# Hand-synchronised AdaLN block (biased attention plus 160-expert FFN): ordering of the FFN's small constant loads

A Trainium2 kernel in raw Bass, reviewed for correctness before it was run.

## The reference

~~~python
import numpy as np
import jax
import jax.numpy as jnp
def _softmax(x, axis=-1):
    return jax.nn.softmax(x, axis=axis)
def _gelu(x):
    return jax.nn.gelu(x, approximate=True)
def _silu(x):
    return jax.nn.silu(x)
def _sigmoid(x):
    return jax.nn.sigmoid(x)
def _layernorm(x, axis=-1, eps=1e-05):
    m = jnp.mean(x, axis=axis, keepdims=True)
    v = jnp.var(x, axis=axis, keepdims=True)
    return (x - m) / jnp.sqrt(v + eps)
def _scatter_add(tgt, idx, src, axis=0):
    return tgt.at[idx].add(src)
def _segment_sum(src, seg, n):
    return jax.ops.segment_sum(src, seg, n)
kernel_name = 'mk_adaln_d1_jaxref_r8_597daf'
def setup_inputs(seed: int=0):
    np.random.seed(seed)
    _w = jnp.asarray
    def _L0_attn_setup():
        import jax, jax.numpy as jnp
        import numpy as np
        import math
        NUM_BUCKETS = 32
        MAX_DISTANCE = 128
        N_HEAD = 16
        HEAD_DIM = 64
        HIDDEN = 128
        def _rel_buckets(S):
            half = NUM_BUCKETS // 2
            max_exact = half // 2
            coeff = (half - max_exact) / math.log(MAX_DISTANCE / max_exact)
            pos = jnp.arange(S, dtype=jnp.int32)
            rel = pos[None, :] - pos[:, None]
            arel = jnp.abs(rel)
            base = jnp.where(rel > 0, half, 0)
            distant = max_exact + (jnp.log(jnp.maximum(arel, 1).astype(jnp.float32) / max_exact) * coeff).astype(jnp.int32)
            distant = jnp.minimum(distant, half - 1)
            return base + jnp.where(arel < max_exact, arel, distant)
        key = jax.random.key(seed)
        k1, k2, k3, k4 = jax.random.split(key, 4)
        B, S = (2, 256)
        std = 1.0 / math.sqrt(HIDDEN)
        x = jax.random.normal(k1, (B, S, HIDDEN), dtype=jnp.float32)
        emb_weight = jax.random.normal(k2, (NUM_BUCKETS, N_HEAD), dtype=jnp.float32) * 0.5
        qkv_w = jax.random.normal(k3, (3 * N_HEAD * HEAD_DIM, HIDDEN), dtype=jnp.float32) * std
        o_w = jax.random.normal(k4, (HIDDEN, N_HEAD * HEAD_DIM), dtype=jnp.float32) * std
        return {'x': x, 'emb_weight': emb_weight, 'qkv_w': qkv_w, 'o_w': o_w}
    _L0_attn_in = _L0_attn_setup()
    def _L0_ffn_setup():
        import jax, jax.numpy as jnp
        import numpy as np
        NUM_EXPERTS = 160
        TOP_K = 8
        ROUTED_SCALE = 2.5
        HIDDEN = 128
        INTER = 64
        key = jax.random.key(seed)
        ks = jax.random.split(key, 7)
        B, S = (1, 256)
        return {'hidden_states': jax.random.normal(ks[0], (B, S, HIDDEN), dtype=jnp.float32), 'router_w': jax.random.normal(ks[1], (NUM_EXPERTS, HIDDEN), dtype=jnp.float32) * 0.02, 'expert_bias': jnp.zeros((NUM_EXPERTS,), dtype=jnp.float32), 'w_gate': jax.random.normal(ks[2], (NUM_EXPERTS, INTER, HIDDEN), dtype=jnp.float32) * 0.02, 'w_down': jax.random.normal(ks[3], (NUM_EXPERTS, HIDDEN, INTER), dtype=jnp.float32) * 0.02, 'w_gate_shared': jax.random.normal(ks[4], (INTER, HIDDEN), dtype=jnp.float32) * 0.02, 'w_down_shared': jax.random.normal(ks[5], (HIDDEN, INTER), dtype=jnp.float32) * 0.02}
    _L0_ffn_in = _L0_ffn_setup()
    _L0_c = _w((lambda *s: np.random.randn(*s).astype(np.float32) * 0.05)(4, 128))
    _L0_wmod = _w((lambda *s: np.random.randn(*s).astype(np.float32) * 0.05)(128, 6 * 128) * 128 ** (-0.5))
    _d = {'L0_attn_x': _L0_attn_in['x'], 'L0_attn_emb_weight': _L0_attn_in['emb_weight'], 'L0_attn_qkv_w': _L0_attn_in['qkv_w'], 'L0_attn_o_w': _L0_attn_in['o_w'], 'L0_ffn_router_w': _L0_ffn_in['router_w'], 'L0_ffn_expert_bias': _L0_ffn_in['expert_bias'], 'L0_ffn_w_gate': _L0_ffn_in['w_gate'], 'L0_ffn_w_down': _L0_ffn_in['w_down'], 'L0_ffn_w_gate_shared': _L0_ffn_in['w_gate_shared'], 'L0_ffn_w_down_shared': _L0_ffn_in['w_down_shared'], 'L0_c': _L0_c, 'L0_wmod': _L0_wmod}
    _x0 = _d['L0_attn_x']
    _d['L0_attn_x'] = jax.random.normal(jax.random.fold_in(jax.random.key(seed), 1), (4, 512, 128), dtype=_x0.dtype)
    del _x0
    return _d
def reference(L0_attn_x, L0_attn_emb_weight, L0_attn_qkv_w, L0_attn_o_w, L0_ffn_router_w, L0_ffn_expert_bias, L0_ffn_w_gate, L0_ffn_w_down, L0_ffn_w_gate_shared, L0_ffn_w_down_shared, L0_c, L0_wmod):
    def _L0_attn_ref(x, emb_weight, qkv_w, o_w):
        import jax, jax.numpy as jnp
        import numpy as np
        import math
        NUM_BUCKETS = 32
        MAX_DISTANCE = 128
        N_HEAD = 16
        HEAD_DIM = 64
        HIDDEN = 128
        def _rel_buckets(S):
            half = NUM_BUCKETS // 2
            max_exact = half // 2
            coeff = (half - max_exact) / math.log(MAX_DISTANCE / max_exact)
            pos = jnp.arange(S, dtype=jnp.int32)
            rel = pos[None, :] - pos[:, None]
            arel = jnp.abs(rel)
            base = jnp.where(rel > 0, half, 0)
            distant = max_exact + (jnp.log(jnp.maximum(arel, 1).astype(jnp.float32) / max_exact) * coeff).astype(jnp.int32)
            distant = jnp.minimum(distant, half - 1)
            return base + jnp.where(arel < max_exact, arel, distant)
        B, S, D = x.shape
        qkv = x @ qkv_w.T
        qkv = qkv.reshape(B, S, 3, N_HEAD, HEAD_DIM)
        q = qkv[:, :, 0].transpose(0, 2, 1, 3)
        k = qkv[:, :, 1].transpose(0, 2, 1, 3)
        v = qkv[:, :, 2].transpose(0, 2, 1, 3)
        bias = emb_weight[_rel_buckets(S)]
        bias = bias.transpose(2, 0, 1)[None]
        scale = HEAD_DIM ** (-0.5)
        scores = jnp.einsum('bhqd,bhkd->bhqk', q, k) * scale + bias
        attn = jax.nn.softmax(scores, axis=-1)
        a = jnp.einsum('bhqk,bhkd->bhqd', attn, v)
        a = a.transpose(0, 2, 1, 3).reshape(B, S, N_HEAD * HEAD_DIM)
        return a @ o_w.T
    def _L0_ffn_ref(hidden_states, router_w, expert_bias, w_gate, w_down, w_gate_shared, w_down_shared):
        import jax, jax.numpy as jnp
        import numpy as np
        NUM_EXPERTS = 160
        TOP_K = 8
        ROUTED_SCALE = 2.5
        HIDDEN = 128
        INTER = 64
        B, S, H = hidden_states.shape
        x = hidden_states.reshape(-1, H)
        T = x.shape[0]
        logits = x @ router_w.T + expert_bias[None, :]
        probs = jax.nn.sigmoid(logits)
        top_w, top_idx = jax.lax.top_k(probs, TOP_K)
        top_w = top_w / (jnp.sum(top_w, axis=-1, keepdims=True) + 1e-09)
        top_w = top_w * ROUTED_SCALE
        combine = jnp.zeros((T, NUM_EXPERTS), dtype=x.dtype)
        combine = combine.at[jnp.arange(T)[:, None], top_idx].set(top_w)
        h1 = jax.nn.silu(jnp.einsum('th,eih->eti', x, w_gate))
        h1w = h1 * combine.T[:, :, None]
        routed = jnp.einsum('eti,ehi->th', h1w, w_down)
        shared = jax.nn.silu(x @ w_gate_shared.T) @ w_down_shared.T
        return (routed + shared).reshape(B, S, H)
    x = L0_attn_x
    mod = (_silu(L0_c) @ L0_wmod).reshape(L0_c.shape[0], 6, 1, -1)
    sa, ca, ga, sb, cb, gb = (mod[:, 0], mod[:, 1], mod[:, 2], mod[:, 3], mod[:, 4], mod[:, 5])
    ga = (2 * (ga >= 0) - 1) * jnp.maximum(jnp.abs(ga), 0.25)
    gb = (2 * (gb >= 0) - 1) * jnp.maximum(jnp.abs(gb), 0.25)
    h = _layernorm(x, axis=-1) * (1 + ca) + sa
    x = x + ga * _L0_attn_ref(h, L0_attn_emb_weight, L0_attn_qkv_w, L0_attn_o_w)
    h = _layernorm(x, axis=-1) * (1 + cb) + sb
    x = x + gb * _L0_ffn_ref(h, L0_ffn_router_w, L0_ffn_expert_bias, L0_ffn_w_gate, L0_ffn_w_down, L0_ffn_w_gate_shared, L0_ffn_w_down_shared)
    return x
_drawn_inputs = setup_inputs
def setup_inputs(seed=0):
    import zlib
    import numpy as np
    out = dict(_drawn_inputs(seed))
    spreads = {'L0_ffn_expert_bias': (0.0, 0.8)}
    factors = {'L0_attn_emb_weight': 2.717,
     'L0_ffn_router_w': 8.0,
     'L0_ffn_w_gate': 8.0,
     'L0_ffn_w_down': 8.0,
     'L0_ffn_w_gate_shared': 8.0,
     'L0_ffn_w_down_shared': 8.0}
    for name, (base, spread) in spreads.items():
        noise = np.random.default_rng([zlib.crc32(name.encode()), seed]).standard_normal(out[name].shape)
        drawn = base * np.exp(spread * noise) if base else spread * noise
        out[name] = jnp.asarray(drawn.astype(out[name].dtype))
    for name, factor in factors.items():
        out[name] = (out[name] * factor).astype(out[name].dtype)
    return out
~~~

## The kernel before

This version failed with a semaphore race:

~~~text
SemaphoreRace: The program ends on core 0 but no engine of the core is ordered after these semaphore increments. Wait for each on core 0 before the program ends (a plain Pool drain also waits for Pool's own DMAs):
  semaphore $108 ld_small: SP (I-63) (incremented it to 64)
~~~

~~~python
import math
from contextlib import ExitStack
import numpy as np
import concourse.bass as bass
from concourse import mybir
from concourse.alu_op_type import AluOpType as ALU
F32 = mybir.dt.float32
F32R = mybir.dt.float32r
ACT = mybir.ActivationFunctionType
AX = mybir.AxisListType
P = 128
B, S, D = 4, 512, 128
H, HD = 16, 64
NBUCKET, MAXDIST = 32, 128
E, I, TOPK = 160, 64, 8
ROUTED = 2.5
LN_EPS, SUM_EPS = 1e-5, 1e-9
T = B * S
QT = S // P
NT = T // P
HPAIRS = H // 2
UNITS = 2 * QT
EPAIRS = E // 2
STRIP = 2 * S - P
QKV = 3 * H * HD
HIGH, LOW = 0, 1
PASSES = ((HIGH, HIGH), (HIGH, LOW), (LOW, HIGH))
BANK_PROJ, BANK_S, BANK_T, BANK_O, BANK_Y = 0, 2, 4, 6, 7
BANK_ACC, BANK_G, BANK_W = 0, 4, 6
ACT_COPIES = (1, 4, 6)
SLOT_QK, SLOT_R, SLOT_V, SLOT_Y = 0, 3, 4, 7
SLOTS_PV = (1, 2, 3, 5)
DEPTH = 4
def transpose_users():
    users = []
    for g in range(HPAIRS * UNITS):
        hp, u = divmod(g, UNITS)
        users.append(("T", g, "act" if u in ACT_COPIES else "dve"))
        if hp >= 1 and u == SLOT_R:
            users.append(("R", hp - 1, "act"))
    users.append(("R", HPAIRS - 1, "act"))
    count = {"act": 0, "dve": 0}
    table = {}
    for idx, (kind, n, engine) in enumerate(users):
        count[engine] += 1
        table[kind, n] = (idx, engine, count[engine])
    return users, table, count
def adaln_block(nc, x, emb, qkv_t, o_t, router_t, expert_bias, gate_t_in, down_t, gate_shared_t,
                down_shared_t, c_t, wmod, bucket_onehot, identity, out):
    users, user_of, copies = transpose_users()
    NU = len(users)
    NA, NV = copies["act"], copies["dve"]
    G = HPAIRS * UNITS
    bias_rows = nc.dram_tensor("bias_rows", [H, 2 * S], F32, kind="Internal").ap()
    comb_rows = nc.dram_tensor("comb_rows", [EPAIRS, 2, T], F32, kind="Internal").ap()
    ctx = ExitStack()
    with ctx:
        def sb(name, shape, dt=F32):
            return ctx.enter_context(nc.sbuf_tensor(name, shape, dt))
        def sem(name):
            return ctx.enter_context(nc.semaphore(name))
        ps = ctx.enter_context(nc.psum_tensor("ps", [P, 8, 512], F32))
        ident = sb("ident", [P, P])
        x_all = sb("x_all", [P, B, QT * D])
        wT = sb("wT", [P, 2, QKV], F32R)
        woT = sb("woT", [P, HPAIRS, D])
        hT = sb("hT", [P, B + 1, 2, S], F32R)
        hcur = sb("hcur", [P, 2, S], F32R)
        strips = sb("strips", [P, H * STRIP])
        PT = sb("PT", [P, 2, 2 * QT * S])
        work = PT[:, :, :].rearrange("p a n -> p (a n)")
        qkH = sb("qkH", [P, 2, S], F32R)
        qkL = sb("qkL", [P, 2, 2, S], F32R)
        stack = sb("stack", [P, 2, 2, 2, S], F32R)
        v_sb = sb("v_sb", [P, 2, QT, 4 * HD])
        s_sb = sb("s_sb", [P, 2, S])
        prob = sb("prob", [P, 4, S])
        r_sb = sb("r_sb", [P, S])
        oT = sb("oT", [P, 2, S])
        yT = r_sb
        nmax = sb("nmax", [P, 4])
        rsum = sb("rsum", [P, 2, UNITS])
        rinv = sb("rinv", [P, 2, UNITS])
        modT = sb("modT", [P, 6, B])
        gate_t = sb("gate_t", [P, 2, B])
        cT = sb("cT", [P, B])
        cS = sb("cS", [P, B])
        stats = sb("stats", [P, NT, 6])
        mv = sb("mv", [P, NT, 2])
        std = sb("std", [P, NT])
        rstd = sb("rstd", [P, NT])
        routerT = sb("routerT", [P, E])
        wgsT = sb("wgsT", [P, I])
        wdsT = sb("wdsT", [I, D])
        ebias = sb("ebias", [1, E])
        ones = sb("ones", [1, P])
        values = v_sb[:, :, :, :].rearrange("p a t n -> p (a t n)")
        qkv_in = work[:, 0:QKV]
        onehot = work[0:NBUCKET, 4096:5120]
        row_sb = work[0:H, 5120:6144]
        xn = work[:, 6144:8192].rearrange("p (n d) -> p n d", d=D)
        wmod_sb = strips[:, 0:6 * D]
        emb_sb = strips[0:NBUCKET, 6 * D:6 * D + H]
        strip3 = strips[:, :].rearrange("p (h n) -> p h n", h=H)
        h2 = work[:, 0:2048].rearrange("p (c s) -> p c s", c=B)
        xn2 = work[:, 2048:4096].rearrange("p (n d) -> p n d", d=D)
        probs = work[:, 4096:4096 + NT * E].rearrange("p (n e) -> p n e", e=E)
        top8 = work[:, 6656:6784].rearrange("p (n k) -> p n k", k=TOPK)
        rest = work[:, 6784:6784 + QT * E].rearrange("p (n e) -> p n e", e=E)
        comb = work[:, 7424:7424 + QT * E].rearrange("p (n e) -> p n e", e=E)
        tsum = sb("tsum", [P, 2, NT])
        cb = strips[:, 0:DEPTH * T].rearrange("p (r t) -> p r t", r=DEPTH)
        combT = strips[:, 8192:8192 + T]
        combT2 = strips[0:E - P, 10240:10240 + T]
        wg_in = strips[:, 12288:12288 + DEPTH * P].rearrange("p (r n) -> p r n", r=DEPTH)
        wdT = strips[:, 12800:12800 + DEPTH * P].rearrange("p (r n) -> p r n", r=DEPTH)
        wgT = wT[:, 0, 0:4 * P].rearrange("p (a m n) -> p a m n", a=2, m=2)
        silu = values[:, 0:2 * S].rearrange("p (a n) -> p a n", a=2)
        hw = prob
        ld = {n: sem("ld_" + n) for n in ("ident", "c", "wmod", "emb", "onehot", "x", "qkv", "ow", "small",
                                          "row", "strips", "hcur")}
        sil_done, mod_mm, mod_done = sem("sil_done"), sem("mod_mm"), sem("mod_done")
        row_mm, row_out = sem("row_mm"), sem("row_out")
        grp_mm, grp_high, grp_used = sem("grp_mm"), sem("grp_high"), sem("grp_used")
        var_done, std_done, xn_done, full_done = sem("var_done"), sem("std_done"), sem("xn_done"), sem("full_done")
        dve_step = sem("dve_step")
        const_done = sem("const_done")
        w_high, w_split = sem("w_high"), sem("w_split")
        s_qk, s_qkh, s_qkl = sem("qk_projected"), sem("qk_high"), sem("qk_low")
        s_stack = [sem("stack_even"), sem("stack_odd")]
        s_s, s_ttr, s_exp, s_t = sem("scores"), sem("biased"), sem("exped"), sem("transposed")
        s_ca, s_cd = sem("copied_by_act"), sem("copied_by_dve")
        s_v, s_vc, s_pv = sem("v_projected"), sem("v_copied"), sem("pv_done")
        s_rinv, s_o = sem("rinv_done"), sem("o_normed")
        s_ymm, s_yg, s_ytr, s_x2 = sem("y_added"), sem("y_gated"), sem("y_transposed"), sem("x_updated")
        s_lg, s_sig, s_comb, s_ctr, s_cev, s_cst = (sem("logits"), sem("sigmoid"), sem("combine"),
                                                    sem("comb_transposed"), sem("comb_copied"), sem("comb_stored"))
        s_sg, s_ss, s_sd = sem("shared_gate"), sem("shared_silu"), sem("shared_down")
        s_wg = [sem(f"gate_weights_loaded{r}") for r in range(DEPTH)]
        s_wd = [sem(f"down_weights_loaded{r}") for r in range(DEPTH)]
        s_cb = [sem(f"rows_loaded{r}") for r in range(DEPTH)]
        s_wh, s_w = sem("weights_high"), sem("weights_split")
        s_g, s_silu, s_mul, s_d = sem("gated"), sem("silu_done"), sem("weighted"), sem("down_done")
        s_z, s_ztr, s_fin, s_out = sem("z_done"), sem("z_transposed"), sem("final"), sem("stored")
        S_AHEAD, PV_AHEAD, O_AHEAD, X2_AHEAD = 1, 4, 1, 1
        W_AHEAD, MUL_AHEAD, D_AHEAD = DEPTH, 4 * DEPTH, 4 * DEPTH
        def copy_unit(copy, g, idx):
            hp, u = divmod(g, UNITS)
            head, qt = divmod(u, QT)
            dst = PT[:, hp % 2, head * QT * S:(head + 1) * QT * S].rearrange("p (k s) -> p k s", s=S)
            return copy(dst[:, :, qt * P:(qt + 1) * P], ps[:, BANK_T + idx % 2, :].rearrange("p (k s) -> p k s", s=P))
        apart = sem("apart")
        block = ctx.enter_context(nc.Block())
        @block.sync
        def _(sp):
            sp.dma_start(ident[:, :], identity).then_inc(ld["ident"], 16)
            sp.dma_start(cT[:, :], c_t).then_inc(ld["c"], 16)
            sp.dma_start(emb_sb, emb).then_inc(ld["emb"], 16)
            sp.dma_start(onehot, bucket_onehot).then_inc(ld["onehot"], 16)
            sp.dma_start(wmod_sb, wmod).then_inc(ld["wmod"], 16)
            sp.dma_start(x_all[:, :, :].rearrange("p b (t d) -> p b t d", d=D),
                         x.rearrange("b (t p) d -> p b t d", p=P)).then_inc(ld["x"], 16)
            sp.dma_start(qkv_in, qkv_t).then_inc(ld["qkv"], 16)
            sp.dma_start(woT[:, :, :], o_t.rearrange("(n p) d -> p n d", p=P)).then_inc(ld["ow"], 16)
            sp.dma_start(routerT[:, :], router_t).then_inc(ld["small"], 16)
            sp.dma_start(wgsT[:, :], gate_shared_t).then_inc(ld["small"], 16)
            sp.dma_start(wdsT[:, :], down_shared_t).then_inc(ld["small"], 16)
            sp.dma_start(ebias[0:1, :], expert_bias).then_inc(ld["small"], 16)
            sp.wait_ge(row_out, 2)
            sp.dma_start(bias_rows, row_sb).then_inc(ld["row"], 16)
            sp.wait_ge(ld["row"], 16)
            sp.wait_ge(mod_mm, 1)
            for k in range(4):
                n = H // 4
                src = bass.AP(bias_rows.tensor, k * n * 2 * S, [[1, P], [2 * S, n], [1, STRIP]])
                sp.dma_start(strip3[:, k * n:(k + 1) * n, :], src).then_inc(ld["strips"], 16)
            sp.wait_ge(grp_used, B)
            sp.dma_start(hcur[:, :, :].bitcast(F32), hT[:, 0, :, :].bitcast(F32)).then_inc(ld["hcur"], 16)
            def stack_pair(par, n):
                sp.wait_ge(s_qkh, n)
                sp.wait_ge(s_qkl, n)
                top, bot = slice(0, HD), slice(HD, P)
                for head, own, other in ((0, top, bot), (1, bot, top)):
                    for to, at in ((stack[own, par, head, :, :], qkH[own, :, :]),
                                   (stack[other, par, head, 0, :], qkL[own, par, 0, :]),
                                   (stack[other, par, head, 1, :], qkH[own, 1, :])):
                        sp.dma_start(to.bitcast(F32), at.bitcast(F32)).then_inc(s_stack[par], 16)
            stack_pair(0, 1)
            with sp.Fori(0, B) as b:
                for hp in range(HPAIRS):
                    sp.wait_ge(s_s, b * G + (UNITS * hp + S_AHEAD))
                    sp.sem_inc(apart, 1)
                    stack_pair((hp + 1) % 2, b * HPAIRS + (hp + 2))
                    if hp == HPAIRS - 2:
                        sp.wait_ge(s_v, b * (HPAIRS // 2) + HPAIRS // 2)
                        sp.sem_inc(apart, 1)
                        sp.dma_start(hcur[:, :, :].bitcast(F32), hT[:, bass.ds(b + 1, 1), :, :].rearrange(
                            "p o l s -> p (o l) s").bitcast(F32)).then_inc(ld["hcur"], 16)
            sp.wait_ge(s_cev, 2 * B)
            flat = comb_rows.rearrange("n two t -> (n two) t")
            sp.dma_start(flat[0:P, :], combT).then_inc(s_cst, 16)
            sp.dma_start(flat[P:E, :], combT2).then_inc(s_cst, 16)
            def load_pair(i, r):
                sp.wait_ge(s_w, i * DEPTH + (r + 1))
                sp.sem_inc(apart, 1)
                sp.dma_start(wg_in[:, r, :], gate_t_in[:, bass.ds(i * (DEPTH * P) + r * P, P)]).then_inc(s_wg[r], 16)
                sp.wait_ge(s_mul, i * (4 * DEPTH) + 4 * (r + 1))
                sp.wait_ge(s_d, i * (4 * DEPTH) + 4 * (r + 1))
                sp.sem_inc(apart, 1)
                sp.dma_start(wdT[:, r, :], down_t[bass.ds(i * (DEPTH * P) + r * P, P), :]).then_inc(s_wd[r], 16)
                for half in range(2):
                    row = comb_rows[bass.ds(i * DEPTH + r, 1), half, :]
                    sp.dma_start(cb[half * I:(half + 1) * I, r, :], row.broadcast_to([I, T])).then_inc(s_cb[r], 16)
            sp.wait_ge(s_cst, 32)
            with sp.Fori(0, EPAIRS // DEPTH) as i:
                for r in range(DEPTH):
                    load_pair(i, r)
            for b in range(B):
                sp.wait_ge(s_fin, b + 1)
                sp.dma_start(out[b].rearrange("(t p) d -> p t d", p=P),
                             x_all[:, b, :].rearrange("p (t d) -> p t d", d=D)).then_inc(s_out, 16)
            sp.wait_ge(s_out, 16 * B)
        @block.tensor
        def _(pe):
            pe.wait_ge(sil_done, 1)
            pe.wait_ge(ld["wmod"], 16)
            for j in range(6):
                last = nc.tensor.matmul(ps[:, BANK_O, j * B:(j + 1) * B], wmod_sb[:, j * D:(j + 1) * D], cS[:, :],
                                        start=True, stop=True)
            pe.wait_ge(ld["emb"], 16)
            pe.wait_ge(ld["onehot"], 16)
            for half in range(2):
                last2 = nc.tensor.matmul(ps[0:H, BANK_PROJ + half, :], emb_sb, onehot[:, half * 512:(half + 1) * 512],
                                         start=True, stop=True)
            last2.then_inc(mod_mm, 1)
            pe.wait_ge(ld["ident"], 16)
            for b in range(B):
                pe.wait_ge(xn_done, b + 1)
                for t in range(QT):
                    last = nc.tensor.transpose(ps[:, BANK_S + b, t * P:(t + 1) * P], xn[:, QT * b + t, :], ident[:, :])
                last.then_inc(grp_mm, 1)
            def project_qk(hp, h_wait):
                pe.wait_ge(ld["hcur"], h_wait)
                for part in range(2):
                    for n, (a, m) in enumerate(PASSES):
                        last = nc.tensor.matmul(ps[:, BANK_PROJ + part, :],
                                                wT[:, a, part * H * HD + hp * P:part * H * HD + (hp + 1) * P],
                                                hcur[:, m, :], start=n == 0, stop=n == 2)
                return last
            def scores(g):
                hp, u = divmod(g % G, UNITS)
                head, qt = divmod(u, QT)
                par = hp % 2
                own = slice(head * HD, (head + 1) * HD)
                nc.tensor.matmul(ps[:, BANK_S + g % 2, :], stack[:, par, head, 0, qt * P:(qt + 1) * P],
                                 stack[:, par, head, 1, :], start=True, stop=False)
                return nc.tensor.matmul(ps[:, BANK_S + g % 2, :], stack[own, par, head, 0, qt * P:(qt + 1) * P],
                                        qkL[own, par, 1, :], start=False, stop=True)
            pe.wait_ge(row_out, 2)
            pe.wait_ge(w_split, 6)
            project_qk(0, 16).then_inc(s_qk, 1)
            pe.wait_ge(s_stack[0], 96)
            pe.wait_ge(grp_used, B)
            for g in range(2):
                scores(g).then_inc(s_s, 1)
            pe.wait_ge(mod_done, 1)
            pe.wait_ge(ld["ow"], 16)
            nc.tensor.transpose(ps[:, BANK_O, 0:P], ident[:, :], ident[:, :]).then_inc(s_s, S_AHEAD)
            nc.tensor.transpose(ps[:, BANK_O, 0:P], ident[:, :], ident[:, :]).then_inc(s_pv, PV_AHEAD)
            with pe.Fori(0, B) as b:
                def bank_of(kind, n):
                    idx, _, _ = user_of[kind, n]
                    if idx >= 2:
                        _, engine, count = user_of[users[idx - 2][:2]]
                        pe.wait_ge(s_ca if engine == "act" else s_cd, b * (NA if engine == "act" else NV) + count)
                    return BANK_T + idx % 2
                def pv(hp, kb):
                    if kb == 0:
                        for engine, s, n in (("act", s_ca, NA), ("dve", s_cd, NV)):
                            done = max(user_of["T", UNITS * hp + u][2] for u in range(UNITS)
                                       if user_of["T", UNITS * hp + u][1] == engine)
                            pe.wait_ge(s, b * n + done)
                        pe.wait_ge(s_vc, b * (HPAIRS // 2) + (hp // 2 + 1))
                        if hp == 0:
                            pe.wait_ge(s_x2, b + X2_AHEAD)
                        else:
                            pe.wait_ge(s_o, b * HPAIRS + (hp + O_AHEAD))
                    for head in range(2):
                        last = nc.tensor.matmul(
                            ps[head * HD:(head + 1) * HD, BANK_O, :],
                            v_sb[:, (hp // 2) % 2, kb, (hp % 2) * P + head * HD:(hp % 2) * P + (head + 1) * HD],
                            PT[:, hp % 2, (head * QT + kb) * S:(head * QT + kb + 1) * S],
                            start=kb == 0, stop=kb == QT - 1, skip_group_check=True)
                    if kb == QT - 1:
                        last.then_inc(s_pv, 1)
                def spread_sums(hp):
                    pe.wait_ge(s_rinv, b * HPAIRS + (hp + 1))
                    bank = bank_of("R", hp)
                    for qt in range(QT):
                        for head in range(2):
                            unit = head * QT + qt
                            last = nc.tensor.matmul(ps[head * HD:(head + 1) * HD, bank, qt * P:(qt + 1) * P],
                                                    rinv[:, hp % 2, unit:unit + 1].broadcast_to([P, HD]), ident[:, :],
                                                    start=True, stop=True, skip_group_check=True)
                    last.then_inc(s_t, 1)
                def project_out(hp):
                    pe.wait_ge(s_o, b * HPAIRS + (hp + 1 + O_AHEAD))
                    nc.tensor.matmul(ps[:, BANK_Y, :], woT[:, hp, :], oT[:, hp % 2, :], start=hp == 0,
                                     stop=hp == HPAIRS - 1, skip_group_check=True).then_inc(s_ymm, 1)
                for g in range(G):
                    hp, u = divmod(g, UNITS)
                    pe.wait_ge(s_ttr, b * G + (g + 1))
                    if (g + 2) % UNITS == 0:
                        nxt = hp + 1
                        pe.wait_ge(s_stack[nxt % 2], b * (96 * HPAIRS // 2) + 96 * (nxt // 2 + 1))
                    scores(g + 2).then_inc(s_s, 1)
                    pe.wait_ge(s_exp, b * G + (g + 1))
                    bank = bank_of("T", g)
                    for kb in range(QT):
                        last = nc.tensor.transpose(ps[:, bank, kb * P:(kb + 1) * P], prob[:, g % 4, kb * P:(kb + 1) * P],
                                                   ident[:, :])
                    last.then_inc(s_t, 1)
                    if u == SLOT_QK:
                        pe.wait_ge(s_qkl, b * HPAIRS + (hp + 1))
                        if hp % 2 == 1:
                            pe.wait_ge(s_vc, b * (HPAIRS // 2) + (hp + 1) // 2)
                        project_qk((hp + 1) % HPAIRS, b * 16 + (16 if hp < HPAIRS - 1 else 32)).then_inc(s_qk, 1)
                    if hp >= 1 and u in SLOTS_PV:
                        pv(hp - 1, SLOTS_PV.index(u))
                    if hp >= 1 and u == SLOT_R:
                        spread_sums(hp - 1)
                    if hp % 2 == 0 and u == SLOT_V:
                        pe.wait_ge(s_qkl, b * HPAIRS + (hp + 2))
                        for t in range(QT):
                            for n, (a, m) in enumerate(PASSES):
                                last = nc.tensor.matmul(
                                    ps[:, BANK_PROJ + t // 2, (t % 2) * 256:(t % 2 + 1) * 256],
                                    hcur[:, a, t * P:(t + 1) * P],
                                    wT[:, m, 2 * H * HD + hp * P:2 * H * HD + (hp + 2) * P],
                                    start=n == 0, stop=n == 2)
                        last.then_inc(s_v, 1)
                    if hp >= 1 and u == SLOT_Y:
                        project_out(hp - 1)
                for kb in range(QT):
                    pv(HPAIRS - 1, kb)
                spread_sums(HPAIRS - 1)
                project_out(HPAIRS - 1)
                pe.wait_ge(s_yg, b + 1)
                for t in range(QT):
                    last = nc.tensor.transpose(ps[:, BANK_O, t * P:(t + 1) * P], yT[:, t * P:(t + 1) * P], ident[:, :])
                last.then_inc(s_ytr, 1)
            pe.wait_ge(s_ttr, B * G + 2)
            for b in range(B):
                pe.wait_ge(xn_done, B + b + 1)
                for t in range(QT):
                    last = nc.tensor.transpose(ps[:, BANK_S + b, t * P:(t + 1) * P], xn2[:, QT * b + t, :], ident[:, :])
                last.then_inc(grp_mm, 1)
            for n in range(NT):
                b = n // QT
                pe.wait_ge(full_done, B + b + 1)
                if n >= 2:
                    pe.wait_ge(s_sig, n - 1)
                nc.tensor.matmul(ps[:, BANK_O + n % 2, 0:E], h2[:, b, (n % QT) * P:(n % QT + 1) * P], routerT[:, :],
                                 start=True, stop=False)
                nc.tensor.matmul(ps[:, BANK_O + n % 2, 0:E], ones[0:1, :], ebias[0:1, :], start=False,
                                 stop=True).then_inc(s_lg, 1)
            for b in range(B):
                pe.wait_ge(s_comb, b + 1)
                pe.wait_ge(grp_used, 2 * B)
                if b >= 1:
                    pe.wait_ge(s_cev, 2 * b)
                for t in range(QT):
                    nc.tensor.transpose(ps[:, BANK_S, t * P:(t + 1) * P], comb[:, t, 0:P], ident[:, :])
                for t in range(QT):
                    last = nc.tensor.transpose(ps[0:E - P, BANK_S + 1, t * P:(t + 1) * P], comb[:, t, P:E], ident[:, :])
                last.then_inc(s_ctr, 1)
            for b in range(B):
                if b >= 2:
                    pe.wait_ge(s_ss, b - 1)
                nc.tensor.matmul(ps[0:I, BANK_G + b % 2, :], wgsT[:, :], h2[:, b, :], start=True,
                                 stop=True).then_inc(s_sg, 1)
            pe.wait_ge(s_cev, 2 * B)
            for b in range(B):
                pe.wait_ge(s_ss, b + 1)
                last = nc.tensor.matmul(ps[:, BANK_ACC + b, :], wdsT[:, :], hw[0:I, b, :], start=True, stop=False,
                                        skip_group_check=True)
            last.then_inc(s_sd, 1)
            nc.tensor.transpose(ps[:, BANK_W, 0:P], ident[:, :], ident[:, :]).then_inc(s_d, D_AHEAD)
            def down(k, last):
                k = k % (4 * DEPTH)
                chunk = k % 4
                return nc.tensor.matmul(ps[:, BANK_ACC + chunk, :], wdT[:, k // 4, :], hw[:, k % 4, :],
                                        start=False, stop=last, skip_group_check=True)
            def round_of(i, first, final):
                for k in range(4 * DEPTH):
                    r, chunk = divmod(k, 4)
                    if chunk == 0:
                        pe.wait_ge(s_w, i * DEPTH + (r + 1 + W_AHEAD))
                    if not (first and k < 2):
                        pe.wait_ge(s_silu, i * (4 * DEPTH) + (k - 1))
                    for n, (a, m) in enumerate(PASSES):
                        last = nc.tensor.matmul(ps[:, BANK_G + k % 2, :], wgT[:, r % 2, a, :], hT[:, chunk, m, :],
                                                start=n == 0, stop=n == 2)
                    last.then_inc(s_g, 1)
                    if not (first and k < 2):
                        pe.wait_ge(s_mul, i * (4 * DEPTH) + (k - 1 + MUL_AHEAD))
                        if chunk == 2:
                            pe.wait_ge(s_wd[r], i * 16 + 16)
                        down(k - 2, False).then_inc(s_d, 1)
            rounds = EPAIRS // DEPTH
            round_of(0, True, False)
            with pe.Fori(1, rounds - 1) as i:
                round_of(i, False, False)
            round_of(rounds - 1, False, True)
            for k in (2, 1):
                pe.wait_ge(s_mul, rounds * 4 * DEPTH - k + 1 + MUL_AHEAD)
                down(-k, True).then_inc(s_d, 1)
            for b in range(B):
                pe.wait_ge(s_z, b + 1)
                if b >= 2:
                    pe.wait_ge(s_fin, b - 1)
                for t in range(QT):
                    last = nc.tensor.transpose(ps[:, BANK_G + b % 2, t * P:(t + 1) * P], hw[:, b, t * P:(t + 1) * P],
                                               ident[:, :])
                last.then_inc(s_ztr, 1)
        @block.scalar
        def _(act):
            act.wait_ge(ld["c"], 16)
            nc.scalar.activation(cS[:, :], cT[:, :], ACT.Silu).then_inc(sil_done, 1)
            act.wait_ge(mod_mm, 1)
            for half in range(2):
                nc.scalar.copy(row_sb[:, half * 512:(half + 1) * 512], ps[0:H, BANK_PROJ + half, :]).then_inc(row_out, 1)
            act.wait_ge(ld["qkv"], 16)
            for k in range(6):
                nc.scalar.mul(wT[:, HIGH, k * 512:(k + 1) * 512], qkv_in[:, k * 512:(k + 1) * 512],
                              HD ** -0.5 if k < 2 else 1.0).then_inc(w_high, 1)
            act.wait_ge(var_done, 1)
            nc.scalar.activation(std[:, :], mv[:, :, 1], ACT.Sqrt).then_inc(std_done, 1)
            for b in range(B):
                act.wait_ge(full_done, b + 1)
                nc.scalar.copy(hT[:, b, HIGH, :], s_sb[:, b % 2, :]).then_inc(grp_high, 1)
            def qk_high(n, hs=None):
                act.wait_ge(s_qk, n)
                if hs is not None:
                    act.wait_ge(*hs)
                nc.scalar.copy(qkH[:, :, :], ps[:, BANK_PROJ:BANK_PROJ + 2, :]).then_inc(s_qkh, 1)
            def exponential(g, n):
                act.wait_ge(s_ttr, n)
                hp, u = divmod(g % G, UNITS)
                nc.scalar.activation(prob[:, g % 4, :], s_sb[:, g % 2, :], ACT.Exp, bias=nmax[:, g % 4:g % 4 + 1],
                                     scale=-1.0, accum_out=rsum[:, hp % 2, u:u + 1]).then_inc(s_exp, 1)
            qk_high(1)
            exponential(0, 1)
            exponential(1, 2)
            with act.Fori(0, B) as b:
                def copy_sums(hp):
                    idx, _, _ = user_of["R", hp]
                    act.wait_ge(s_t, b * NU + (idx + 1))
                    act.wait_ge(s_o, b * HPAIRS + (hp + O_AHEAD))
                    nc.scalar.copy(r_sb[:, :], ps[:, BANK_T + idx % 2, :]).then_inc(s_ca, 1)
                for g in range(G):
                    hp, u = divmod(g, UNITS)
                    exponential(g + 2, b * G + (g + 3))
                    if hp >= 1 and u == SLOT_R + 1:
                        copy_sums(hp - 1)
                    if u in ACT_COPIES:
                        idx, _, _ = user_of["T", g]
                        act.wait_ge(s_t, b * NU + (idx + 1))
                        if u == ACT_COPIES[0]:
                            act.wait_ge(s_pv, b * HPAIRS + (hp - 1 + PV_AHEAD))
                        copy_unit(nc.scalar.copy, g, idx).then_inc(s_ca, 1)
                    if u == SLOT_QK + 1:
                        qk_high(b * HPAIRS + (hp + 2),
                                (s_stack[hp % 2], b * (96 * HPAIRS // 2) + 96 * (hp // 2 + 1)))
                    if hp % 2 == 0 and u == SLOT_V + 1:
                        act.wait_ge(s_v, b * (HPAIRS // 2) + (hp // 2 + 1))
                        act.wait_ge(s_pv, b * HPAIRS + (hp - 2 + PV_AHEAD))
                        nc.scalar.copy(v_sb[:, (hp // 2) % 2, :, :].rearrange("p t n -> p (t n)"),
                                       ps[:, BANK_PROJ:BANK_PROJ + 2, :].rearrange("p k n -> p (k n)")).then_inc(s_vc, 1)
                copy_sums(HPAIRS - 1)
            act.wait_ge(var_done, 2)
            nc.scalar.activation(std[:, :], mv[:, :, 1], ACT.Sqrt).then_inc(std_done, 1)
            for b in range(B):
                act.wait_ge(full_done, B + b + 1)
                nc.scalar.copy(hT[:, b, HIGH, :], h2[:, b, :]).then_inc(grp_high, 1)
            for n in range(NT):
                act.wait_ge(s_lg, n + 1)
                nc.scalar.activation(probs[:, n, :], ps[:, BANK_O + n % 2, 0:E], ACT.Sigmoid).then_inc(s_sig, 1)
            for b in range(B):
                act.wait_ge(s_sg, b + 1)
                nc.scalar.activation(hw[0:I, b, :], ps[0:I, BANK_G + b % 2, :], ACT.Silu).then_inc(s_ss, 1)
            def weights_high(i, r):
                act.wait_ge(s_wg[r], i * 16 + 16)
                nc.scalar.copy(wgT[:, r % 2, HIGH, :], wg_in[:, r, :]).then_inc(s_wh, 1)
            weights_high(0, 0)
            def round_of(i, first, final):
                for k in range(4 * DEPTH):
                    r, chunk = divmod(k, 4)
                    act.wait_ge(s_g, i * (4 * DEPTH) + (k + 1))
                    if not (first and k < 2):
                        act.wait_ge(s_mul, i * (4 * DEPTH) + (k - 1 + MUL_AHEAD))
                    nc.scalar.activation(silu[:, k % 2, :], ps[:, BANK_G + k % 2, :], ACT.Silu).then_inc(s_silu, 1)
                    if chunk == 1 and not (final and r == DEPTH - 1):
                        weights_high(i + (r + 1) // DEPTH, (r + 1) % DEPTH)
            rounds = EPAIRS // DEPTH
            round_of(0, True, False)
            with act.Fori(1, rounds - 1) as i:
                round_of(i, False, False)
            round_of(rounds - 1, False, True)
        @block.vector
        def _(dve):
            steps = [0]
            def then(ins):
                steps[0] += 1
                ins.then_inc(dve_step, 1)
                dve.wait_ge(dve_step, steps[0])
            nc.vector.memset(ones[:, :], 1.0)
            nc.vector.memset(hT[:, B, :, :].bitcast(F32), 0.0).then_inc(const_done, 1)
            def layer_norm(which, dst):
                for n in range(NT):
                    last = nc.vector.bn_stats(stats[:, n, :], x_all[:, n // QT, (n % QT) * D:(n % QT + 1) * D])
                then(last)
                for n in range(NT):
                    last = nc.vector.bn_aggr(mv[:, n, :], stats[:, n, :])
                then(last)
                nc.vector.tensor_scalar_add(mv[:, :, 1], mv[:, :, 1], LN_EPS).then_inc(var_done, 1)
                dve.wait_ge(std_done, which + 1)
                then(nc.vector.reciprocal(rstd[:, :], std[:, :]))
                for n in range(NT):
                    last = nc.vector.tensor_scalar(dst[:, n, :], x_all[:, n // QT, (n % QT) * D:(n % QT + 1) * D],
                                                   mv[:, n, 0:1], rstd[:, n:n + 1], ALU.subtract, ALU.mult)
                    if n % QT == QT - 1:
                        last.then_inc(xn_done, 1)
            dve.wait_ge(ld["x"], 16)
            layer_norm(0, xn)
            for k in range(6):
                dve.wait_ge(w_high, k + 1)
                nc.vector.scalar_tensor_tensor(
                    out=wT[:, LOW, k * 512:(k + 1) * 512], in0=qkv_in[:, k * 512:(k + 1) * 512],
                    scalar=HD ** -0.5 if k < 2 else 1.0, in1=wT[:, HIGH, k * 512:(k + 1) * 512].bitcast(F32),
                    op0=ALU.mult, op1=ALU.subtract).then_inc(w_split, 1)
            dve.wait_ge(mod_mm, 1)
            then(nc.vector.tensor_copy(modT[:, :, :].rearrange("p j b -> p (j b)"), ps[:, BANK_O, 0:6 * B]))
            for j in (1, 4):
                then(nc.vector.tensor_scalar_add(modT[:, j, :], modT[:, j, :], 1.0))
            for j in (2, 5):
                then(nc.vector.tensor_scalar(gate_t[:, 0, :], modT[:, j, :], 0.0, 2.0, ALU.is_ge, ALU.mult))
                then(nc.vector.scalar_tensor_tensor(out=gate_t[:, 1, :], in0=modT[:, j, :], scalar=-1.0,
                                                    in1=modT[:, j, :], op0=ALU.mult, op1=ALU.max))
                then(nc.vector.tensor_scalar(gate_t[:, 1, :], gate_t[:, 1, :], 0.25, None, ALU.max))
                then(nc.vector.scalar_tensor_tensor(out=modT[:, j, :], in0=gate_t[:, 0, :], scalar=-1.0,
                                                    in1=gate_t[:, 1, :], op0=ALU.add, op1=ALU.mult))
            nc.vector.tensor_scalar_add(gate_t[:, 0, :], modT[:, 0, :], 0.0).then_inc(mod_done, 1)
            def modulate(b, dst, shift, first):
                bank = BANK_S + b
                dve.wait_ge(grp_mm, first + b + 1)
                nc.vector.tensor_scalar(dst, ps[:, bank, :], modT[:, shift + 1, b:b + 1], modT[:, shift, b:b + 1],
                                        ALU.mult, ALU.add).then_inc(full_done, 1)
                dve.wait_ge(grp_high, first + b + 1)
                nc.vector.tensor_tensor(hT[:, b, LOW, :], dst, hT[:, b, HIGH, :].bitcast(F32),
                                        ALU.subtract).then_inc(grp_used, 1)
            for b in range(B):
                modulate(b, s_sb[:, b % 2, :], 0, 0)
            nc.vector.memset(gate_t[:, 1, 0:1], 0.0).then_inc(s_o, O_AHEAD)
            nc.vector.memset(gate_t[:, 1, 1:2], 0.0).then_inc(s_x2, X2_AHEAD)
            def qk_low(par, n):
                dve.wait_ge(s_qkh, n)
                nc.vector.tensor_tensor(qkL[:, par, :, :], ps[:, BANK_PROJ:BANK_PROJ + 2, :], qkH[:, :, :].bitcast(F32),
                                        ALU.subtract).then_inc(s_qkl, 1)
            def add_bias(g, n):
                hp, u = divmod(g % G, UNITS)
                head, qt = divmod(u, QT)
                dve.wait_ge(s_s, n)
                dve.sem_inc(apart, 1)
                at = strip3[:, 2 * hp + head, qt * P:qt * P + S]
                backwards = bass.AP(at.tensor, at.offset + S - 1, [list(at.ap[0]), [-1, S]])
                nc.vector.tensor_tensor_reduce(out=s_sb[:, g % 2, :], in0=ps[:, BANK_S + g % 2, :],
                                               in1=backwards, scale=-1.0, scalar=3.0e38,
                                               op0=ALU.add, op1=ALU.min,
                                               accum_out=nmax[:, g % 4:g % 4 + 1]).then_inc(s_ttr, 1)
            qk_low(0, 1)
            dve.wait_ge(ld["strips"], 64)
            add_bias(0, 1)
            add_bias(1, 2)
            with dve.Fori(0, B) as b:
                def invert_sums(hp):
                    dve.wait_ge(s_exp, b * G + UNITS * (hp + 1))
                    nc.vector.reciprocal(rinv[:, hp % 2, :], rsum[:, hp % 2, :]).then_inc(s_rinv, 1)
                def normalise(hp):
                    dve.wait_ge(s_pv, b * HPAIRS + (hp + 1 + PV_AHEAD))
                    dve.wait_ge(s_ca, b * NA + user_of["R", hp][2])
                    if hp >= 2:
                        dve.wait_ge(s_ymm, b * HPAIRS + (hp - 1))
                    nc.vector.tensor_tensor(oT[:, hp % 2, :], ps[:, BANK_O, :], r_sb[:, :], ALU.mult).then_inc(s_o, 1)
                for g in range(G):
                    hp, u = divmod(g, UNITS)
                    dve.wait_ge(s_exp, b * G + (g + 1))
                    add_bias(g + 2, b * G + (g + 3 + S_AHEAD))
                    if u not in ACT_COPIES:
                        idx, _, _ = user_of["T", g]
                        dve.wait_ge(s_t, b * NU + (idx + 1))
                        if u == 0:
                            dve.wait_ge(s_pv, b * HPAIRS + (hp - 1 + PV_AHEAD))
                        copy_unit(nc.vector.tensor_copy, g, idx).then_inc(s_cd, 1)
                    if u == SLOT_QK + 1:
                        dve.wait_ge(s_s, b * G + (UNITS * hp + S_AHEAD))
                        qk_low((hp + 1) % 2, b * HPAIRS + (hp + 2))
                        if hp >= 1:
                            invert_sums(hp - 1)
                    if hp >= 1 and u == SLOTS_PV[-1] + 1:
                        normalise(hp - 1)
                invert_sums(HPAIRS - 1)
                normalise(HPAIRS - 1)
                dve.wait_ge(s_ymm, b * HPAIRS + HPAIRS)
                nc.vector.tensor_scalar(yT[:, :], ps[:, BANK_Y, :], modT[:, 2, bass.ds(b, 1)], None,
                                        ALU.mult).then_inc(s_yg, 1)
                dve.wait_ge(s_ytr, b + 1)
                x_b = x_all[:, bass.ds(b, 1), :].rearrange("p o n -> p (o n)")
                nc.vector.tensor_tensor(x_b, x_b, ps[:, BANK_O, :], ALU.add).then_inc(s_x2, 1)
            dve.wait_ge(s_x2, B + X2_AHEAD)
            layer_norm(1, xn2)
            for b in range(B):
                modulate(b, h2[:, b, :], 3, B)
            for b in range(B):
                dve.wait_ge(s_sig, QT * (b + 1))
                for t in range(QT):
                    last = nc.vector.max(top8[:, QT * b + t, :], probs[:, QT * b + t, :])
                then(last)
                if b >= 1:
                    dve.wait_ge(s_ctr, b)
                for t in range(QT):
                    nc.vector.match_replace(rest[:, t, :], top8[:, QT * b + t, :], probs[:, QT * b + t, :], 0.0)
                then(nc.vector.tensor_reduce(tsum[:, 0, QT * b:QT * (b + 1)], top8[:, QT * b:QT * (b + 1), :], AX.X, ALU.add))
                then(nc.vector.tensor_scalar_add(tsum[:, 0, QT * b:QT * (b + 1)], tsum[:, 0, QT * b:QT * (b + 1)], SUM_EPS))
                then(nc.vector.reciprocal(tsum[:, 1, QT * b:QT * (b + 1)], tsum[:, 0, QT * b:QT * (b + 1)]))
                then(nc.vector.tensor_tensor(comb[:, :, :], probs[:, QT * b:QT * (b + 1), :], rest[:, :, :], ALU.subtract))
                for t in range(QT):
                    last = nc.vector.tensor_scalar(comb[:, t, :], comb[:, t, :], tsum[:, 1, QT * b + t:QT * b + t + 1],
                                                   ROUTED, ALU.mult, ALU.mult)
                last.then_inc(s_comb, 1)
                dve.wait_ge(s_ctr, b + 1)
                nc.vector.tensor_copy(combT[:, b * S:(b + 1) * S], ps[:, BANK_S, :]).then_inc(s_cev, 1)
                nc.vector.tensor_copy(combT2[:, b * S:(b + 1) * S], ps[0:E - P, BANK_S + 1, :]).then_inc(s_cev, 1)
            nc.vector.memset(gate_t[:, 1, 2:3], 0.0).then_inc(s_mul, MUL_AHEAD)
            nc.vector.memset(gate_t[:, 1, 3:4], 0.0).then_inc(s_w, W_AHEAD)
            def weights_low(i, r):
                dve.wait_ge(s_wh, i * DEPTH + (r + 1))
                nc.vector.tensor_tensor(wgT[:, r % 2, LOW, :], wg_in[:, r, :], wgT[:, r % 2, HIGH, :].bitcast(F32),
                                        ALU.subtract).then_inc(s_w, 1)
            weights_low(0, 0)
            dve.wait_ge(s_sd, 1)
            def round_of(i, first, final):
                for k in range(4 * DEPTH):
                    r, chunk = divmod(k, 4)
                    if chunk == 0:
                        dve.wait_ge(s_cb[r], i * 32 + 32)
                    dve.wait_ge(s_silu, i * (4 * DEPTH) + (k + 1))
                    dve.wait_ge(s_d, i * (4 * DEPTH) + (k - 3 + D_AHEAD))
                    nc.vector.tensor_tensor(hw[:, k % 4, :], silu[:, k % 2, :], cb[:, r, chunk * S:(chunk + 1) * S],
                                            ALU.mult).then_inc(s_mul, 1)
                    if chunk == 1 and not (final and r == DEPTH - 1):
                        weights_low(i + (r + 1) // DEPTH, (r + 1) % DEPTH)
            rounds = EPAIRS // DEPTH
            round_of(0, True, False)
            with dve.Fori(1, rounds - 1) as i:
                round_of(i, False, False)
            round_of(rounds - 1, False, True)
            dve.wait_ge(s_d, rounds * 4 * DEPTH + D_AHEAD)
            for b in range(B):
                nc.vector.tensor_scalar(hw[:, b, :], ps[:, BANK_ACC + b, :], modT[:, 5, b:b + 1], None,
                                        ALU.mult).then_inc(s_z, 1)
            for b in range(B):
                dve.wait_ge(s_ztr, b + 1)
                nc.vector.tensor_tensor(x_all[:, b, :], x_all[:, b, :], ps[:, BANK_G + b % 2, :],
                                        ALU.add).then_inc(s_fin, 1)
def bucket_table():
    half = NBUCKET // 2
    exact = half // 2
    table = np.zeros((NBUCKET, 2 * S), np.float32)
    for col in range(2 * S - 1):
        rel = (S - 1) - col
        n = abs(rel)
        bucket = n
        if n >= exact:
            ratio, bucket = MAXDIST // exact, exact
            while bucket < half - 1 and n ** (half - exact) >= exact ** (half - exact) * ratio ** (bucket + 1 - exact):
                bucket += 1
        table[bucket + (half if rel > 0 else 0), col] = 1.0
    return table
_LAYOUT = {
    "L0_attn_x": None,
    "L0_attn_emb_weight": None,
    "L0_attn_qkv_w": np.transpose,
    "L0_attn_o_w": np.transpose,
    "L0_ffn_router_w": np.transpose,
    "L0_ffn_expert_bias": lambda w: w.reshape(1, E),
    "L0_ffn_w_gate": lambda w: w.reshape(E * I, D).T,
    "L0_ffn_w_down": lambda w: w.transpose(0, 2, 1).reshape(E * I, D),
    "L0_ffn_w_gate_shared": np.transpose,
    "L0_ffn_w_down_shared": np.transpose,
    "L0_c": np.transpose,
    "L0_wmod": None,
}
def kernel(**inputs):
    import concourse.bacc as bacc
    from concourse.bass_utils import run_bass_kernel_spmd
    nc = bacc.Bacc("TRN2", target_bir_lowering=False, num_devices=1)
    arrays, args = {}, []
    a = {n: np.asarray(inputs[n]) for n in _LAYOUT}
    given = [(n, np.ascontiguousarray(lay_out(a[n]) if lay_out else a[n])) for n, lay_out in _LAYOUT.items()]
    given += [("bucket_onehot", bucket_table()), ("identity", np.eye(P, dtype=np.float32))]
    for name, a in given:
        arrays[f"in_{name}"] = a
        args.append(nc.dram_tensor(f"in_{name}", a.shape, mybir.dt.from_np(a.dtype), kind="ExternalInput").ap())
    out = nc.dram_tensor("out_block", (B, S, D), F32, kind="ExternalOutput").ap()
    adaln_block(nc, *args, out)
    result = run_bass_kernel_spmd(nc, [arrays], core_ids=[0])
    return result.results[0]["out_block"]
~~~

## The change

The kernel runs a whole AdaLN transformer block on one core, with four engine streams ordered by explicit semaphores. Attention uses split float32r projections and relative-position bias strips; the FFN uses top-8 routing over 80 expert pairs. The router weights, shared-expert weights and expert bias arrive by four DMAs that share the semaphore `ld_small`. This version makes the tensor engine wait for all four before its first router matmul, so those loads are ordered before their readers and before the program ends.

~~~diff
--- before.py
+++ after.py
@@ -354,8 +354,9 @@
                 pe.wait_ge(xn_done, B + b + 1)
                 for t in range(QT):
                     last = nc.tensor.transpose(ps[:, BANK_S + b, t * P:(t + 1) * P], xn2[:, QT * b + t, :], ident[:, :])
                 last.then_inc(grp_mm, 1)
+            pe.wait_ge(ld["small"], 64)
             for n in range(NT):
                 b = n // QT
                 pe.wait_ge(full_done, B + b + 1)
                 if n >= 2:
~~~

## The check

The check is the build for the chip, then a run in the instruction-level simulator with its race detector on. The run must end, and the outputs must be finite and agree with the reference within bounds. The ways it can end:

A. it passes
B. a data race: two accesses to the same memory (SBUF, PSUM or DRAM) that nothing orders, a PSUM bank conflict among them
C. a semaphore race: a wait that different increments can meet, or an increment or clear that is not ordered with a wait and can change what the wait sees
D. deadlock or hang: instructions wait on each other for ever, whether the build finds the cycle, the simulator stops, or the run times out
E. NaN or inf turns up in an output or on the way
F. wrong values: finite, but they differ from the reference by more than the check allows
G. a read of memory that was never written or still holds another tile's data, or an access out of bounds
H. the build refuses the kernel: no space, an operand or instruction that the hardware rules do not allow, or a check of the builder such as low-precision accumulation
I. the chip stops the program with an error

## The review, before the run

**The changed line.** Four SP DMAs (`routerT`, `wgsT`, `wdsT`, `ebias`) each add 16 to `ld["small"]`, which nothing else increments. `pe.wait_ge(ld["small"], 64)` therefore needs all four, and no partial mixture can satisfy it. PE is the only reader of these tensors, and every read (router, bias, shared gate, shared down) comes later in its stream. SP issues the loads before any wait, so the new wait cannot block. The earlier report named only this semaphore.

**Bias strips.** They overwrite `wmod_sb` and `emb_sb` only after `mod_mm`. DVE waits for 64. The DRAM row store is waited for through `ld["row"]`.

**`stack`, `qkH`, `qkL`.**
- The initial dummy makes score m≥2 leave `s_s` at m+2. SP's wait for 64b+8hp+1 therefore covers every score of pair hp-1 before its slot is refilled.
- `stack[0]` reaches 96+384(b+1). The wait at g=62 asks for 384b+480, the same number.
- `qk_high` waits for the DMAs that read the old `qkH`. `qk_low` waits for the scores that read the old `qkL`.

**`hcur`.** The reload waits for `s_v` = 4b+4, which follows the last reads of the old batch on PE. The last trip loads the zeroed `hT[:, B]`; its count is 80, as PE asks.

**Transpose banks.** There are 72 users per batch, so parity holds across trips. ACT handles 32 and DVE 40. R precedes T at u=4 both in the table and in ACT's stream. Indices 0 and 1 need no wait: PE has already passed `s_cd` for T63 and, through `s_o`, the copy of R7.

**`PT`, `v_sb`, `oT`, `r_sb`.**
- `s_pv` = 8b+hp+3 means pv(hp-2) is done, including at hp=0 across batches.
- The `v_sb` wait covers pv(hp-3).
- `oT` waits for project_out(hp-2).
- `r_sb` doubles as `yT`, but copy_sums(0) of the next batch follows a PE increment issued after the y transposes.

**Score pipeline.** `s_sb` is protected by `s_exp`. `prob` is protected because scores(g+2) follows T(g-2) on PE. `rsum` is inverted before its parity returns. The two trailing exponentials touch nothing read later.

**PSUM.** The two pv heads use different quadrants. V groups in one bank run one after another, so `start` does not harm finished data. Banks 0–3 are opened once by the shared expert and accumulate with `start=False`. The final DVE read waits for `s_d` = 336 = 16+320. Reuse of banks 2–7 in the FFN is covered by `s_ttr`, `xn_done`, `grp_used`, `s_sig`, `s_cev`, `s_ss`, `s_silu`, `s_z` and `s_fin`.

**Expert ring.** For pair n, the load waits `s_w` ≥ n+1 and `s_mul`, `s_d` ≥ 4n+4. Each means pair n-4 is finished. `hw` waits for down K-4, `silu` for multiply K-2, and the gate bank for silu K-2. SP prefetches four pairs, and no cycle of waits was found. `s_cb` needs both row DMAs.

**Same-engine DVE hazards.** Dependent short operations go through `then`. The rest have a wait between them; `ones` and the zero memset, which other engines read, rely on in-order completion.

**Space, layout and values.** SBUF comes to about 211,000 bytes per partition against about 212,800. The reversed strip gives rel = k-q. `scale=-1.0` with `min` yields the negated maximum that `Exp` needs. The layouts of `o_w`, `w_gate` and `w_down` match. `probs` minus `rest` keeps exactly the top eight. Three float32r passes keep projection error small, and the router matmul is plain fp32.

**Least trusted.** The earlier report does not show whether data races were examined before the end-of-program semaphore check. A hazard elsewhere could still be waiting, most plausibly where only in-order completion on one engine orders two accesses. After that comes a near-tie in top-8 selection.

A 0.82, B 0.05, C 0.04, D 0.02, E 0.01, F 0.04, G 0.01, H 0.005, I 0.005

Forecast: A

## The result

The version passed the check.

## Why

The earlier run stopped on one complaint. The program ended with nothing ordered after the increment that took `ld_small` to 64. The code agrees: four DMAs end in `.then_inc(ld["small"], 16)`, and the version before has no wait on that semaphore in any stream. The same program with one added line passes, so that pair of runs decides the cause.

**The added wait.** `pe.wait_ge(ld["small"], 64)` asks for the full sum, 4 × 16, and nothing else increments the semaphore. The DMA page of the Trainium skill says that when DMAs in flight share a semaphore, a count below the full sum does not show which bytes have landed.
- A wait for 48 could be met before one load finished, and would leave the last increment unordered.
- A wait above 64 would never be met.
- A wait on SP at the end would answer the complaint, yet would not by itself order PE's reads of `routerT`, `wgsT`, `wdsT` and `ebias`.

The line sits on PE, the only reader, before the first router matmul. SP issues the four loads before its first wait, `sp.wait_ge(row_out, 2)`, so PE cannot be blocking them.

**Counts over the batch loop.** `s_stack[0]` gets 96 before the loop and 4 × 96 per trip, 1632 after four trips. PE's last wait, b = 3 and hp = 7, asks for 1152 + 480 = 1632. `ld["hcur"]` gets 16 + 4 × 16 = 80, and the last projection asks for 48 + 32 = 80. One load fewer would have hung PE.

**Shared semaphores used again.** The next six DMAs on one `stack` slot must not start while PE still waits for the last six. SP first waits for `b * G + (UNITS * hp + S_AHEAD)` on `s_s`. With the dummy increment, that means the scores of pair hp-1 have finished, and PE issues those after its own stack wait. `s_cb[r]` is held likewise by the `s_mul` wait in `load_pair`.

**PSUM in the FFN.** Banks 0–3 are opened by the shared expert with `start=True`, and `down` adds with `start=False`. DVE reads these sums only after `s_d` reaches 16 + 320 = 336. A second `start=True` would have dropped partial sums.

**Expert ring.** Pair n is loaded into its slot once `s_w` ≥ n+1 and `s_mul`, `s_d` ≥ 4n+4. With head starts of 4 and 16, that means pair n-4 is finished. A head start on `s_d` larger by one could have let the `wdT` load overwrite weights that the last `down` of pair n-4 still reads.

**Not settled.** Before the change, PE's reads of the four tensors had no wait on `ld_small` ahead of them either, yet the report shows only the end-of-program complaint. The evidence does not show whether the detector would also have called those reads a data race. Nor does it show whether the earlier output was numerically right, nor the size of the error in the passing run.

## On a chip

The ScalarE page of the Trainium skill says that activations are spline fits with set error budgets, a loose one for `Sqrt`. A simulator pass does not settle how a near-tie in the top-8 choice, which sits behind `Sqrt` and `Exp`, would fall on a chip. No chip run is shown.

## The review in hindsight

The forecast was right. The deciding step was the first one: counting four increments of 16, finding no other incrementer, finding PE to be the only reader, and seeing that SP issues the loads before any wait. That closed the reported complaint and ruled out a new hang at the added line.

The rest of the review treated the earlier report as no proof that other places were clean, and worked through counts and reuse by number. The `s_stack`, `hcur` and `s_d` totals it gave agree with the code when recounted. The place it trusted least, a hazard hidden behind the earlier stop, was a fair doubt, and the run closed it for this check.

One gap is small. The review did not say that PE's reads in the version before had no wait on `ld_small` ahead of them. The added line therefore put a wait ahead of those reads as well as ordering a leftover semaphore.

## What to carry to other kernels

When a tool reports a DMA increment that nothing is ordered after, look for the readers of that DMA's data before choosing where the wait goes. Put the wait on each reading engine ahead of its first read, or on an engine whose later increment it then waits for; a wait placed only at the end would quiet the message and not by itself order the reads. When several loads in flight together share one semaphore, wait for their full sum, since a smaller count does not show which load has landed. A report that names one fault does not show the rest is clean, so recount the other semaphores too.
